# A change to a kernel

A Trainium2 kernel in Tile for eight cores. Each change is traced through the code before it is run; then its result is given, and at the end why.

## The inputs

From the reference program:

~~~python
kernel_name = 'mk_xattn_seq_d2_seqx_r8_f164f6'
~~~

The reference program's inputs, by name, type and shape, before any split over the cores:

~~~text
x: bfloat16 [8, 256, 160]
ctx_768: bfloat16 [8, 512, 96]
L0_xattn_n1_g: bfloat16 [160]
L0_xattn_n1_b: bfloat16 [160]
L0_xattn_q1: bfloat16 [160, 160]
L0_xattn_k1: bfloat16 [160, 160]
L0_xattn_v1: bfloat16 [160, 160]
L0_xattn_o1_w: bfloat16 [160, 160]
L0_xattn_o1_b: bfloat16 [160]
L0_xattn_n2_g: bfloat16 [160]
L0_xattn_n2_b: bfloat16 [160]
L0_xattn_q2: bfloat16 [160, 160]
L0_xattn_k2: bfloat16 [96, 160]
L0_xattn_v2: bfloat16 [96, 160]
L0_xattn_o2_w: bfloat16 [160, 160]
L0_xattn_o2_b: bfloat16 [160]
L0_xattn_n3_g: bfloat16 [160]
L0_xattn_n3_b: bfloat16 [160]
L0_xattn_ff_w1: bfloat16 [160, 1280]
L0_xattn_ff_b1: bfloat16 [1280]
L0_xattn_ff_w2: bfloat16 [640, 160]
L0_xattn_ff_b2: bfloat16 [160]
L1_xattn_Wq: bfloat16 [160, 160]
L1_xattn_Wk: bfloat16 [96, 160]
L1_xattn_Wv: bfloat16 [96, 160]
L1_xattn_Wq_ca: bfloat16 [4, 160]
L1_xattn_Wk_ca: bfloat16 [96, 160]
L1_xattn_Wv_ca: bfloat16 [96, 160]
L1_xattn_Wout: bfloat16 [160, 160]
L1_xattn_b_out: bfloat16 [160]
~~~

## The kernel

This version passes the check below. Parts that the changes do not touch are left out, as marked.

~~~python
from concourse import mybir
import concourse.bass as bass
BF = mybir.dt.bfloat16
F32 = mybir.dt.float32
I32 = mybir.dt.int32
ACTF = mybir.ActivationFunctionType
ALU = mybir.AluOpType
AX = mybir.AxisListType
ET = mybir.EngineType
def input_shard_spec():
    b = ("core_a", "core_b", "hbm")
    return {"x": (b, None, None), "ctx_768": (b, None, None)}
def kernel(tc, ins, outs):
    nc = tc.nc
    out = outs[0]
    L0 = lambda n: ins["L0_xattn_" + n]
    L1 = lambda n: ins["L1_xattn_" + n]
    S8 = 8.0 ** -0.5
    S20 = 20.0 ** -0.5
    G = nc.gpsimd
    V = nc.vector
    A = nc.scalar
    with (
        tc.tile_pool(name="sb", bufs=1) as sb,
        tc.tile_pool(name="pp", bufs=4) as pp,
        tc.psum_pool(name="ps", bufs=1) as psp,
    ):
        def T(name, shape, dt=BF):
            return sb.tile(shape, dt, name=name)
        cnt = [0, 0]
        def PB(bank, shape, dt=F32):
            cnt[0] += 1
            return psp.tile(shape, dt, name="b%d_%d" % (bank, cnt[0]), offset=2048 * bank)
        def MS(shape, dt=F32):
            return PB(7, shape, dt)
        def AV(shape=(128, 512), dt=F32):
            return PB(6, list(shape), dt)
        def SC():
            cnt[1] ^= 1
            return PB(3 - 3 * cnt[1], [128, 3, 512])
        def mm(o, l, r, start=True, stop=True, **kw):
            nc.tensor.matmul(o, l, r, start=start, stop=stop, **kw)
        with tc.manual_schedule(engines={ET.PE, ET.DVE, ET.Activation, ET.Pool}):
            def wload(name, src, bias=None):
                t = T(name, [81 if bias is not None else 80, 2, src.shape[1]])
                SP.dma_start(out=t[0:80], in_=src.rearrange("(k p) n -> p k n", p=80))
                if bias is not None:
                    SP.dma_start(out=t[80:81, 1, :], in_=bias.rearrange("(o n) -> o n", o=1))
                return t
            def gbload(n):
                t = T(n + "gb_b", [80, 2, 2])
                with nc.allow_non_contiguous_dma(reason="tiny"):
                    SP.dma_start(out=t[:, 0, :], in_=L0(n + "_g").rearrange("(k p) -> p k", p=80))
                    SP.dma_start(out=t[:, 1, :], in_=L0(n + "_b").rearrange("(k p) -> p k", p=80))
                return t, T(n + "gb", [80, 2, 2], F32)
            def load(name, src):
                t = T(name, list(src.shape))
                SP.dma_start(out=t[:], in_=src[:, :])
                return t
            SP = nc.sync
# ... lines 61 to 106 left out
            V.tensor_scalar(mask[:], lid[:], plf[:, 0:1], None, ALU.is_equal)
            def ln_stats(xin, n):
                st = T("st" + n, [128, 6], F32)
                mv = T("mv" + n, [128, 2], F32)
                rs = T("rs" + n, [128, 1], F32)
                V.bn_stats(st[:], xin)
                V.bn_aggr(mv[:], st[:])
                V.tensor_scalar(rs[:], mv[:, 1:2], 1e-5, None, ALU.add)
                G.tensor_tensor(rs[:], rs[:], nhalf[:], ALU.pow)
                return mv, rs
            def ln_norm(xin, n, mv, rs):
                xn = T("xn" + n, [128, 160])
                V.tensor_scalar(xn[:], xin, mv[:, 0:1], rs[:, 0:1], ALU.subtract, ALU.mult)
                return xn
            def transp80(src, pt, ident_n=128):
                for k in range(2):
                    nc.tensor.transpose(pt[:, k, :], src[:, 80 * k:80 * k + 80], ident[:ident_n, :ident_n])
            def ln_hT(xn, gb, hT, cols, banks):
                if len(banks) == 1:
                    pt = PB(banks[0], [80, 2, 128], BF)
                    ps = [pt[:, 0, :], pt[:, 1, :]]
                else:
                    ps = [PB(bk, [80, 128], BF)[:] for bk in banks]
                for k in range(2):
                    nc.tensor.transpose(ps[k], xn[:, 80 * k:80 * k + 80], ident[:])
                for k in range(2):
                    if k < len(banks) - 1:
                        A.activation(hT[0:80, k, cols], ps[k], ACTF.Identity, bias=gb[:, 1, k:k + 1], scale=gb[:, 0, k:k + 1])
                    else:
                        V.tensor_scalar(hT[0:80, k, cols], ps[k], gb[:, 0, k:k + 1], gb[:, 1, k:k + 1], ALU.mult, ALU.add)
            reps = {}
            def rep(w, name):
                r = T(name, [80, 2, 4, 32])
                G.tensor_copy(r[:], w[0:80, :, None, 128:160].to_broadcast([80, 2, 4, 32]))
                reps[id(w)] = r
            def wblk(w, k, blk):
                if blk == 0:
                    return w[0:80, k, 0:128]
                return reps[id(w)][:, k].rearrange("p a b -> p (a b)")
            def projT(ps, w, blk, hT, cols):
                for k in range(2):
                    mm(ps, wblk(w, k, blk), hT[0:80, k, cols], start=(k == 0), stop=(k == 1))
            def qmask(ps, dst):
                V.tensor_tensor(dst, ps[:, None, :].to_broadcast([128, 4, 128]),
                                mask[:, :, None].to_broadcast([128, 4, 128]), ALU.mult)
# ... lines 152 to 186 left out
            cnt[1] = 1
            def front():
                ps = MS([128, 256])
                projT(ps[:], k1, 1, h1T, slice(0, 256))
                V.tensor_copy(kT1[:, 1, :], ps[:])
                ps = AV([128, 320])
                for jt in range(2):
                    for k in range(2):
                        mm(ps[:, 160 * jt:160 * jt + 160], h1T[:, k, 128 * jt:128 * jt + 128], v1[0:80, k, :], start=(k == 0), stop=(k == 1))
                V.tensor_copy(va1[:, :, :, 0:8], ps[:].rearrange("p (t h d) -> p t h d", t=2, d=8))
            def rest1():
                for blk in range(2):
                    ps = MS([128, 128])
                    projT(ps[:], q1, blk, h1T, h1)
                    qmask(ps[:], qm1[1][:, blk])
                    yield 1
                ps = MS([128, 512])
                mm(ps[:], k2r[:].rearrange("p a b -> p (a b)"), ctxT[:])
                V.tensor_copy(kT2[:, 1, :], ps[:])
                yield 1
                for c in range(2):
                    ps = MS([128, 320])
                    for t in range(2):
                        mm(ps[:, 160 * t:160 * t + 160], ctxT[:, 128 * (2 * c + t):128 * (2 * c + t) + 128], v2[:])
                    V.tensor_copy(va2[:, 2 * c:2 * c + 2, :, 0:8], ps[:].rearrange("p (t h d) -> p t h d", t=2, d=8))
                    if c == 0:
                        yield 1
            class Att:
                def __init__(self, units, smat, avmat, scale, fin):
                    self.units, self.smat, self.avmat, self.scale, self.fin = units, smat, avmat, scale, fin
                    self.av, self.first = None, True
            tasks = []
            def spawn(gen, at=None):
                try:
                    t = [gen, next(gen), at is not None]
                    tasks.insert(len(tasks) if at is None else at, t)
                except StopIteration:
                    pass
            def step(t):
                try:
                    t[1] = next(t[0])
                except StopIteration:
                    tasks.remove(t)
            def pull():
                free, ran = True, False
                for i, t in enumerate(list(tasks)):
                    if t[1] > 0:
                        t[1] -= 1
                        if i == 0 and t[1] < 2:
                            free = False
                    elif free and not ran:
                        step(t)
                        ran = True
            def lazy(gen):
                yield 0
                yield from gen
            def finish(t):
                while t in tasks:
                    step(t)
            def finish_all():
                while tasks:
                    step(tasks[0])
            def groups_of(a):
                gs = [a.units[i:i + 3] for i in range(0, len(a.units), 3)]
                return [Group(a, us, i == len(gs) - 1) for i, us in enumerate(gs)]
            class Group:
                def __init__(self, a, us, last):
                    self.a, self.us, self.last = a, us, last
                def scores(self):
                    self.sc = SC()
                    for s, u in enumerate(self.us):
                        self.a.smat(u, self.sc[:, s, :])
                def consume(self):
                    self.p = pp.tile([128, 3, 512], BF, name="p")
                    m = len(self.us)
                    A.activation(self.p[:, 0:m, :], self.sc[:, 0:m, :], ACTF.Exp, scale=self.a.scale)
                def post(self):
                    a = self.a
                    if a.av is None:
                        a.av = AV([128, 512], F32)
                    for s, u in enumerate(self.us):
                        a.avmat(u, self.p[:, s, :], a)
                    if self.last:
                        spawn(a.fin(a.av), sum(t[2] for t in tasks))
            def stream(items, pre=None, hooks={}):
                n = len(items)
                for it in items[0:2]:
                    it.scores()
                if pre:
                    pre()
                for g, it in enumerate(items):
                    it.consume()
                    last = getattr(it, "last", False)
                    if last:
                        it.post()
                    if g + 2 < n:
                        items[g + 2].scores()
                    if not last and not (g + 1 < n and getattr(items[g + 1], "last", False)):
                        pull()
                    if not last:
                        it.post()
                    if g < n - 1:
                        pull()
                    if g in hooks:
                        hooks[g]()
            def attn8(qm, kT, va, njt, fin):
                units = []
                for kk in range(njt):
                    units += [(rg, kk, rg, 0) for rg in range(4)]
                units += [(4, jt, jt % 4, 1) for jt in range(njt)]
                def smat(u, o):
                    g, jt, rg, blk = u
                    r = slice(32 * rg, 32 * rg + 32)
                    mm(o, kT[r, blk, 128 * jt:128 * jt + 128], qm[r, blk, :, :].rearrange("p a b -> p (a b)"))
                def avmat(u, p, a):
                    g, jt, rg, blk = u
                    for lh in range(4):
                        h = 4 * g + lh
                        mm(a.av[:, 9 * h:9 * h + 9], p[:, 128 * lh:128 * lh + 128], va[:, jt, h, :],
                           start=a.first, stop=True, skip_group_check=True)
                        a.first = False
                return Att(units, smat, avmat, S8, fin)
            def norm(av, H, d, n, P=128):
                a3 = av[:P, 0:H * (d + 1)].rearrange("p (h e) -> p h e", e=d + 1)
                rl = T("rl" + n, [P, H], F32)
                V.reciprocal(rl[:], a3[:, :, d])
                o = T("on" + n, [P, H, d])
                V.tensor_tensor(o[:], a3[:, :, 0:d], rl[:, :, None].to_broadcast([P, H, d]), ALU.mult)
                return o[:].rearrange("p h e -> p (h e)")
            oTs = {}
            for n in ("10", "11", "20", "21", "30", "31"):
                oTs[n] = T("oT" + n, [81, 2, 128])
                G.memset(oTs[n][64:81, 1, :], 1.0)
            def otrans(o, n):
                pt = MS([80, 2, 128], BF)
                transp80(o, pt)
                V.tensor_copy(oTs[n][0:80], pt[:])
                return oTs[n]
            def oproj(oT, w, res, xo):
                ps = MS([128, 160])
                mm(ps[:], oT[0:80, 0, :], w[0:80, 0, :], True, False)
                mm(ps[:], oT[0:81, 1, :], w[0:81, 1, :], False, True)
                V.tensor_tensor(xo, ps[:], res, ALU.add)
            def chain(av, n, w, res, xo, gb, gbb, hT, banks):
                o = norm(av, 20, 8, n)
                yield 1
                oT = otrans(o, n)
                yield 0
                oproj(oT, w, res, xo)
                mv, rs = ln_stats(xo, n + "n")
                if gbb is not None:
                    V.tensor_copy(gb[:], gbb[:])
                yield 3
                xn = ln_norm(xo, n + "n", mv, rs)
                ln_hT(xn, gb, hT, slice(0, 128), banks)
                yield 0
            x1 = [T("x1%d" % h, [128, 160], F32) for h in range(2)]
            x2 = [T("x2%d" % h, [128, 160], F32) for h in range(2)]
            x3 = [T("x3%d" % h, [128, 160], F32) for h in range(2)]
            h2T = [T("h2T%d" % h, [80, 2, 128]) for h in range(2)]
            qm2 = [T("qm2%d" % h, [128, 2, 4, 128]) for h in range(2)]
            h3T = [T("h3T%d" % h, [81, 2, 128]) for h in range(2)]
            for h in range(2):
                G.memset(h3T[h][64:81, 1, :], 1.0)
            rep(q2, "q2r")
            chain1_ready = []
            def chain1(hf):
                def f(av):
                    yield from chain(av, "1%d" % hf, o1, x[:, hf, :], x1[hf][:], gb2, gb2b if hf == 0 else None, h2T[hf], ((7, 2), (7,))[hf])
                    for blk in range(2):
                        ps = MS([128, 128])
                        projT(ps[:], q2, blk, h2T[hf], slice(0, 128))
                        qmask(ps[:], qm2[hf][:, blk])
                        if blk == 0:
                            chain1_ready.append(hf)
                            yield 1
                return f
            def chain2(hf):
                def f(av):
                    yield from chain(av, "2%d" % hf, o2, x1[hf][:], x2[hf][:], gb3, gb3b if hf == 0 else None, h3T[hf], ((7,), (7, 5))[hf])
                return f
            spawn_rest = lambda: (front(), spawn(lazy(rest1())))
            stream([g for hf in range(2) for g in groups_of(attn8(qm1[hf], kT1, va1, 2, chain1(hf)))], pre=spawn_rest)
            while len(tasks) > 2:
                step(tasks[-1])
            while not chain1_ready:
                step(tasks[0])
            G.memset(b2z[:], 0.0)
            SP.dma_start(out=b2z[80:81, :], in_=L0("ff_b2").rearrange("(o n) -> o n", o=1))
            def gap20(w, name, rows):
                g = T(name, [rows, 8, 32])
                G.memset(g[:], 0.0)
                G.tensor_copy(g[:, :, 0:20], w[:].rearrange("p (h d) -> p h d", d=20))
                return g[:].rearrange("p h e -> p (h e)")
            kT3 = T("kT3", [128, 2, 512])
            wkg = gap20(wk, "wkg", 96)
            sel = T("sel", [80, 4, 32])
            G.memset(sel[:], 0.0)
            G.affine_select(out=sel[:], in_=sel[:], compare_op=ALU.not_equal, fill=1.0, base=0,
                            pattern=[[-20, 4], [-1, 32]], channel_multiplier=1)
            G.memset(sel[:, :, 20:32], 0.0)
            E = T("E", [96, 2, 128])
# ... lines 389 to 399 left out
            wqg = T("wqg", [128, 2, 8, 32])
            G.memset(wqg[:], 0.0)
            xg = T("xg", [128, 2, 8, 32])
            G.memset(xg[:], 0.0)
# ... lines 404 to 409 left out
            Mt = T("Mt", [80, 2, 32])
            Nt = T("Nt", [32, 160])
            wqcag = gap20(wqca, "wqcag", 4)
            caT = ctxT[:].rearrange("p (t j) -> p t j", j=128)[:, :, 127]
            def prepare():
                for blk in range(2):
                    ps = MS([128, 512])
                    mm(ps[:], wkg[:, 128 * blk:128 * blk + 128], ctxT[:])
                    V.tensor_copy(kT3[:, blk, :], ps[:])
                    yield 1
                for c in range(2):
                    ps = MS([128, 320])
                    for t in range(2):
                        mm(ps[:, 160 * t:160 * t + 160], ctxT[:, 128 * (2 * c + t):128 * (2 * c + t) + 128], wv[:])
                    V.tensor_copy(va3[:, 2 * c:2 * c + 2, :, 0:20], ps[:].rearrange("p (t h d) -> p t h d", t=2, d=20))
                    yield 1
                ps = MS([128, 320])
                for blk in range(2):
                    mm(ps[:, 160 * blk:160 * blk + 160], sel[:].rearrange("p a b -> p (a b)"), wq[:, blk, :])
                V.tensor_copy(wqg[:, :, :, 0:20], ps[:].rearrange("p (b h d) -> p b h d", b=2, d=20))
                yield 1
                ps = MS([96, 256])
                mm(ps[:], ca[:], wqcag)
                V.tensor_scalar(qcn[:].rearrange("p h e -> p (h e)"), ps[:], S20, None, ALU.mult)
                yield 1
                pt = MS([80, 2, 160], BF)
                for a in range(2):
                    for b in range(2):
                        nc.tensor.transpose(pt[:, a, 80 * b:80 * b + 80], wq[:, b, 80 * a:80 * a + 80], ident[:80, :80])
                V.tensor_copy(wqT[:], pt[:])
                yield 1
                pt = MS([128, 2, 96], BF)
                for blk in range(2):
                    nc.tensor.transpose(pt[:, blk, :], qcn[:, 4 * blk:4 * blk + 4, :].rearrange("p h e -> p (h e)"), ident[:96, :96])
                V.tensor_copy(qcT[:], pt[:])
                yield 1
                ps = MS([80, 2, 2, 4])
                for i, w in enumerate((wkca, wvca)):
                    for k in range(2):
                        mm(ps[:, i, k, :], w[:, 80 * k:80 * k + 80], caT)
                for i, dst in enumerate((kb, vb)):
                    V.tensor_tensor(dst[:], ps[:, i, :, None, :].to_broadcast([80, 2, 8, 4]),
                                    hmask[:, :, :, None].to_broadcast([80, 2, 8, 4]), ALU.mult)
                yield 1
                ps = MS([80, 512])
                for b in range(2):
                    for a in range(2):
                        mm(ps[:, 32 * b:32 * b + 32], wqT[:, a, 80 * b:80 * b + 80], kb[:, a, :, :].rearrange("p h t -> p (h t)"), start=(a == 0), stop=(a == 1))
                for a in range(2):
                    mm(ps[0:32, 64:224], vb[:, a, :, :].rearrange("p h t -> p (h t)"), wo[0:80, a, :], start=(a == 0), stop=(a == 1))
                V.tensor_scalar(Mt[:].rearrange("p a n -> p (a n)"), ps[:, 0:64], S20, None, ALU.mult)
                V.tensor_copy(Nt[:], ps[0:32, 64:224])
            FFB = ((0, 5), (1, 6), (2, 7), (3, 8), (4, 9), (5, 4), (8, 0), (9, 1), (10, 2), (11, 3))
            def ff1(hf, sc, lo, hi):
                for o, f in FFB[lo:hi]:
                    d = sc[:, o // 4, 128 * (o % 4):128 * (o % 4) + 128]
                    mm(d, w1[0:80, 0, 128 * f:128 * f + 128], h3T[hf][0:80, 0, :], True, False)
                    mm(d, w1[0:81, 1, 128 * f:128 * f + 128], h3T[hf][0:81, 1, :], False, True)
            ge = [T("ge%d" % h, [128, 640]) for h in range(2)]
            ff = [T("ff%d" % h, [128, 640]) for h in range(2)]
            def ffgelu(hf, sc):
                A.activation(ge[hf][:], sc[:].rearrange("p a b -> p (a b)")[:, 0:640], ACTF.Gelu)
            def ffmult(hf, sc):
                V.tensor_tensor(ff[hf][:, 0:512], sc[:, 2, :], ge[hf][:, 0:512], ALU.mult)
                V.tensor_tensor(ff[hf][:, 512:640], sc[:, 1, 128:256], ge[hf][:, 512:640], ALU.mult)
            xgT = T("xgT", [128, 2, 256])
            qT3 = T("qT3", [128, 2, 256])
            mnx = [T("mnx%d" % h, [96, 2, 4], F32) for h in range(2)]
            def ff2(hf):
                ps = AV([128, 160], F32)
                mm(ps[:], h3T[hf][0:81, 1, :], b2z[:], True, False)
                for f in range(5):
                    mm(ps[:], ff[hf][:, 128 * f:128 * f + 128], w2[:, f, :], start=False, stop=(f == 4))
                V.tensor_tensor(xg[:, hf, :, 0:20], ps[:].rearrange("p (h d) -> p h d", d=20),
                                x2[hf][:].rearrange("p (h d) -> p h d", d=20), ALU.add)
                return ps
            def xfinal(hf, ps):
                V.tensor_tensor(x3[hf][:], ps[:], x2[hf][:], ALU.add)
            def xtrans(hf):
                cols = slice(128 * hf, 128 * hf + 128)
                pt = MS([128, 2, 128], BF)
                for blk in range(2):
                    nc.tensor.transpose(pt[:, blk, :], xg[:, hf, 4 * blk:4 * blk + 4, :].rearrange("p h e -> p (h e)"), ident[:])
                V.tensor_copy(xgT[:, :, cols], pt[:])
            def qproj3(hf):
                cols = slice(128 * hf, 128 * hf + 128)
                ps = MS([128, 2, 128])
                for cb in range(2):
                    for rb in range(2):
                        mm(ps[:, cb, :], wqg[:, rb, 4 * cb:4 * cb + 4, :].rearrange("p h e -> p (h e)"), xgT[:, rb, cols],
                           start=(rb == 0), stop=(rb == 1))
                V.tensor_copy(qT3[:, :, cols], ps[:])
            class CaMax:
                def __init__(self, hf, before=None, after=None):
                    self.hf, self.before, self.after = hf, before, after
                def scores(self):
                    if self.before:
                        self.before()
                    cols = slice(128 * self.hf, 128 * self.hf + 128)
                    self.sc = SC()
                    self.ps = MS([96, 256])
                    for blk in range(2):
                        for lh in range(4):
                            r = slice(32 * lh, 32 * lh + 32)
                            d = self.sc[0:96, lh, 128 * blk:128 * blk + 128] if lh < 3 else self.ps[:, 128 * blk:128 * blk + 128]
                            mm(d, qcT[r, blk, :], xgT[r, blk, cols])
                    m = mnx[self.hf]
                    V.tensor_reduce(m[:, :, 0:3].rearrange("p b l -> p l b"), self.sc[0:96, :, 0:256].rearrange("p l (b j) -> p l b j", b=2),
                                    AX.X, ALU.max, negate=True)
                    V.tensor_reduce(m[:, :, 3], self.ps[:].rearrange("p (b j) -> p b j", b=2), AX.X, ALU.max, negate=True)
                    if self.after:
                        self.after()
                def consume(self):
                    pass
                def post(self):
                    pass
            scA = []
            def early_ff():
                scA.append(SC())
                ff1(0, scA[0], 0, 2)
            spawn(lazy(prepare()))
            stream([g for hf in range(2) for g in groups_of(attn8(qm2[hf], kT2, va2, 4, chain2(hf)))], hooks={12: early_ff})
            while len(tasks) > 1:
                step(tasks[-1] if not tasks[-1][2] else tasks[0])
            cB = tasks[0]
            scA = scA[0]
            ff1(0, scA, 2, 6)
            ffgelu(0, scA)
            step(cB)
            ff1(0, scA, 6, 10)
            step(cB)
            ffmult(0, scA)
            step(cB)
            ps = ff2(0)
            finish(cB)
            xfinal(0, ps)
            scB = SC()
            ff1(1, scB, 0, 6)
            ffgelu(1, scB)
            xtrans(0)
            ff1(1, scB, 6, 10)
            qproj3(0)
            ffmult(1, scB)
            CaMax(0).scores()
            ps = ff2(1)
            p2T = T("p2T", [32, 256])
            qcm = T("qcm", [128, 2, 96])
            def ca_query():
                V.tensor_tensor(qcn[:, :, 20:21], mnx[0][:].rearrange("p b l -> p (b l)")[:, :, None],
                                mnx[1][:].rearrange("p b l -> p (b l)")[:, :, None], ALU.min)
                pt = MS([128, 2, 96], BF)
                for blk in range(2):
                    nc.tensor.transpose(pt[:, blk, :], qcn[:, 4 * blk:4 * blk + 4, :].rearrange("p h e -> p (h e)"), ident[:96, :96])
                V.tensor_copy(qcm[:], pt[:])
            ca_av = []
            class CaGroup:
                def __init__(self, hs, first):
                    self.hs, self.first = hs, first
                def scores(self):
                    self.sc = SC()
                    for blk in range(2):
                        for jt in range(2):
                            for s, lh in enumerate(self.hs):
                                r = slice(32 * lh, 32 * lh + 32)
                                c = 96 * (2 * blk + jt)
                                mm(self.sc[:, s, c:c + 96], xgT[r, blk, 128 * jt:128 * jt + 128], qcm[r, blk, :])
                def consume(self):
                    m = len(self.hs)
                    self.p = pp.tile([128, 3, 512], BF, name="p")
                    A.activation(self.p[:, 0:m, 0:384], self.sc[:, 0:m, 0:384], ACTF.Exp)
                def post(self):
                    first = self.first
                    if first:
                        ca_av.append(MS([96, 512]))
                    av = ca_av[0]
                    for s, lh in enumerate(self.hs):
                        for blk in range(2):
                            h = 4 * blk + lh
                            for jt in range(2):
                                c = 96 * (2 * blk + jt)
                                mm(av[0:96, 21 * h:21 * h + 21], self.p[:, s, c:c + 96], xg[:, jt, h, 0:21],
                                   start=first, stop=True, skip_group_check=True)
                                first = False
                    if not self.first:
                        spawn(ca_tail(), 0)
            def ca_tail():
                c1 = norm(ca_av[0], 8, 20, "ca", 96)
                yield 0
                pt = MS([80, 2, 96], BF)
                transp80(c1, pt, 96)
                c1T = T("c1T", [80, 2, 96])
                V.tensor_copy(c1T[:], pt[:])
                yield 0
                p2s = MS([96, 8, 4])
                for k in range(2):
                    mm(p2s[:].rearrange("p h t -> p (h t)"), c1T[:, k, :], Mt[:, k, :], start=(k == 0), stop=(k == 1))
                mx = T("mx", [96, 8], F32)
                V.tensor_reduce(mx[:], p2s[:], AX.X, ALU.max)
                sd = T("sd", [96, 8, 4], F32)
                V.tensor_tensor(sd[:], p2s[:], mx[:, :, None].to_broadcast([96, 8, 4]), ALU.subtract)
                pe = T("pe", [96, 8, 4], F32)
                A.activation(pe[:], sd[:], ACTF.Exp)
                sm = T("sm", [96, 8], F32)
                V.tensor_reduce(sm[:], pe[:], AX.X, ALU.add)
                rsm = T("rsm", [96, 8], F32)
                V.reciprocal(rsm[:], sm[:])
                p2 = T("p2", [96, 8, 4])
                V.tensor_tensor(p2[:], pe[:], rsm[:, :, None].to_broadcast([96, 8, 4]), ALU.mult)
                yield 1
                pq = MS([32, 256])
                mm(pq[:], p2[:].rearrange("p h t -> p (h t)"), E[:].rearrange("p h j -> p (h j)"))
                V.tensor_copy(p2T[:], pq[:])
            mine = T("mine", [128, 2, 160])
            def attn20(hf, fin):
                cols = slice(128 * hf, 128 * hf + 128)
                def smat(h, o):
                    r = slice(32 * (h % 4), 32 * (h % 4) + 32)
                    for jt in range(4):
                        mm(o[:, 128 * jt:128 * jt + 128], kT3[r, h // 4, 128 * jt:128 * jt + 128], qT3[r, h // 4, cols])
                def avmat(h, p, a):
                    for jt in range(4):
                        mm(a.av[:, 21 * h:21 * h + 21], p[0:127, 128 * jt:128 * jt + 128], va3[0:127, jt, h, :],
                           start=a.first, stop=True, skip_group_check=True)
                        a.first = False
                return Att(list(range(8)), smat, avmat, S20, fin)
            def fin3(hf):
                def f(av):
                    o = norm(av, 8, 20, "3%d" % hf)
                    yield 0
                    oT = otrans(o, "3%d" % hf)
                    yield 0
                    if hf == 0:
                        oproj(oT, wo, x3[0][:], x3[0][:])
                    else:
                        po = MS([128, 160])
                        mm(po[:], oT[0:80, 0, :], wo[0:80, 0, :], True, False)
                        mm(po[:], oT[0:81, 1, :], wo[0:81, 1, :], False, False)
                        mm(po[:], p2T[:, 128:256], Nt[:], False, True)
                        V.tensor_tensor(mine[:, 1, :], po[:], x3[1][:], ALU.add)
                return f
            gA, gB = [groups_of(attn20(hf, fin3(hf))) for hf in range(2)]
            smax = CaMax(1, lambda: (xtrans(1), xfinal(1, ps)), lambda: qproj3(1))
            c0, c1 = CaGroup((0, 1, 2), True), CaGroup((3,), False)
            c0s = c0.scores
            c0.scores = lambda: (ca_query(), c0s())
            stream([gA[0], smax, gA[1], gA[2], c0, c1] + gB)
            while len(tasks) > 1:
                step(tasks[-1])
            pa = AV([128, 160], F32)
            mm(pa[:], p2T[:, 0:128], Nt[:])
            V.tensor_tensor(mine[:, 0, :], pa[:], x3[0][:], ALU.add)
            finish_all()
        every = T("every", [128, 8, 320])
        with tc.collective(replica_groups=[list(range(8))], shared_outs=[every[:]], sems=1) as cc:
            (recv,) = cc.sems
            inc = cc.remote_dma_broadcast_einops(every[:], mine[:].rearrange("p h d -> p (h d)"), remote_sem=recv,
                                                 repeat="R p f -> S p R f")
            cc.wait_inc(recv, inc, acquire=[every[:]])
        nc.sync.dma_start(out=out[:, :, :].rearrange("r (p h) d -> p r (h d)", h=2), in_=every[:])
~~~

## The check

Each version is built for the chip and then run in the instruction-level simulator with its race detector on. The run must end, and the outputs must be finite and agree with the reference within bounds. A version can fail by a data race, a semaphore race, a deadlock, NaN or inf, wrong values, a read of memory that it has not written, or a refusal by the build. The simulator fills memory that was never written with NaN and refuses most reads of bytes that still belong to an earlier tile. Tile gives a tile its slot at its first write; tiles of one tag take their slots in the order in which the code first writes them, while other ready work may be reordered; a deadlock over slots is found when the kernel is built.

## Change 1, to the kernel above

~~~diff
--- before.py
+++ after.py
@@ -220,6 +220,7 @@
                 try:
                     t = [gen, next(gen), at is not None]
                     tasks.insert(len(tasks) if at is None else at, t)
+                    return t
                 except StopIteration:
                     pass
             def step(t):
@@ -285,7 +286,7 @@
                         pull()
                     if not last:
                         it.post()
-                    if g < n - 1:
+                    if g < n - 1 and not (getattr(items[g + 1], "last", False)):
                         pull()
                     if g in hooks:
                         hooks[g]()
@@ -313,64 +314,7 @@
                 o = T("on" + n, [P, H, d])
                 V.tensor_tensor(o[:], a3[:, :, 0:d], rl[:, :, None].to_broadcast([P, H, d]), ALU.mult)
                 return o[:].rearrange("p h e -> p (h e)")
-            oTs = {}
-            for n in ("10", "11", "20", "21", "30", "31"):
-                oTs[n] = T("oT" + n, [81, 2, 128])
-                G.memset(oTs[n][64:81, 1, :], 1.0)
-            def otrans(o, n):
-                pt = MS([80, 2, 128], BF)
-                transp80(o, pt)
-                V.tensor_copy(oTs[n][0:80], pt[:])
-                return oTs[n]
-            def oproj(oT, w, res, xo):
-                ps = MS([128, 160])
-                mm(ps[:], oT[0:80, 0, :], w[0:80, 0, :], True, False)
-                mm(ps[:], oT[0:81, 1, :], w[0:81, 1, :], False, True)
-                V.tensor_tensor(xo, ps[:], res, ALU.add)
-            def chain(av, n, w, res, xo, gb, gbb, hT, banks):
-                o = norm(av, 20, 8, n)
-                yield 1
-                oT = otrans(o, n)
-                yield 0
-                oproj(oT, w, res, xo)
-                mv, rs = ln_stats(xo, n + "n")
-                if gbb is not None:
-                    V.tensor_copy(gb[:], gbb[:])
-                yield 3
-                xn = ln_norm(xo, n + "n", mv, rs)
-                ln_hT(xn, gb, hT, slice(0, 128), banks)
-                yield 0
-            x1 = [T("x1%d" % h, [128, 160], F32) for h in range(2)]
-            x2 = [T("x2%d" % h, [128, 160], F32) for h in range(2)]
-            x3 = [T("x3%d" % h, [128, 160], F32) for h in range(2)]
-            h2T = [T("h2T%d" % h, [80, 2, 128]) for h in range(2)]
-            qm2 = [T("qm2%d" % h, [128, 2, 4, 128]) for h in range(2)]
-            h3T = [T("h3T%d" % h, [81, 2, 128]) for h in range(2)]
-            for h in range(2):
-                G.memset(h3T[h][64:81, 1, :], 1.0)
             rep(q2, "q2r")
-            chain1_ready = []
-            def chain1(hf):
-                def f(av):
-                    yield from chain(av, "1%d" % hf, o1, x[:, hf, :], x1[hf][:], gb2, gb2b if hf == 0 else None, h2T[hf], ((7, 2), (7,))[hf])
-                    for blk in range(2):
-                        ps = MS([128, 128])
-                        projT(ps[:], q2, blk, h2T[hf], slice(0, 128))
-                        qmask(ps[:], qm2[hf][:, blk])
-                        if blk == 0:
-                            chain1_ready.append(hf)
-                            yield 1
-                return f
-            def chain2(hf):
-                def f(av):
-                    yield from chain(av, "2%d" % hf, o2, x1[hf][:], x2[hf][:], gb3, gb3b if hf == 0 else None, h3T[hf], ((7,), (7, 5))[hf])
-                return f
-            spawn_rest = lambda: (front(), spawn(lazy(rest1())))
-            stream([g for hf in range(2) for g in groups_of(attn8(qm1[hf], kT1, va1, 2, chain1(hf)))], pre=spawn_rest)
-            while len(tasks) > 2:
-                step(tasks[-1])
-            while not chain1_ready:
-                step(tasks[0])
             G.memset(b2z[:], 0.0)
             SP.dma_start(out=b2z[80:81, :], in_=L0("ff_b2").rearrange("(o n) -> o n", o=1))
             def gap20(w, name, rows):
@@ -411,23 +355,83 @@
             Nt = T("Nt", [32, 160])
             wqcag = gap20(wqca, "wqcag", 4)
             caT = ctxT[:].rearrange("p (t j) -> p t j", j=128)[:, :, 127]
+            oTs = {}
+            for n in ("10", "11", "20", "21", "30", "31"):
+                oTs[n] = T("oT" + n, [81, 2, 128])
+                G.memset(oTs[n][64:81, 1, :], 1.0)
+            def otrans(o, n):
+                pt = MS([80, 2, 128], BF)
+                transp80(o, pt)
+                V.tensor_copy(oTs[n][0:80], pt[:])
+                return oTs[n]
+            def oproj(oT, w, res, xo):
+                ps = MS([128, 160])
+                mm(ps[:], oT[0:80, 0, :], w[0:80, 0, :], True, False)
+                mm(ps[:], oT[0:81, 1, :], w[0:81, 1, :], False, True)
+                V.tensor_tensor(xo, ps[:], res, ALU.add)
+            def chain(av, n, w, res, xo, gb, gbb, hT, banks, lazily=False):
+                if lazily:
+                    yield 0
+                o = norm(av, 20, 8, n)
+                yield 1
+                oT = otrans(o, n)
+                yield 0
+                oproj(oT, w, res, xo)
+                mv, rs = ln_stats(xo, n + "n")
+                if gbb is not None:
+                    V.tensor_copy(gb[:], gbb[:])
+                yield 3
+                xn = ln_norm(xo, n + "n", mv, rs)
+                ln_hT(xn, gb, hT, slice(0, 128), banks)
+                yield 0
+            x1 = [T("x1%d" % h, [128, 160], F32) for h in range(2)]
+            x2 = [T("x2%d" % h, [128, 160], F32) for h in range(2)]
+            x3 = [T("x3%d" % h, [128, 160], F32) for h in range(2)]
+            h2T = [T("h2T%d" % h, [80, 2, 128]) for h in range(2)]
+            qm2 = [T("qm2%d" % h, [128, 2, 4, 128]) for h in range(2)]
+            h3T = [T("h3T%d" % h, [81, 2, 128]) for h in range(2)]
+            for h in range(2):
+                G.memset(h3T[h][64:81, 1, :], 1.0)
+            chain1_ready = []
+            def chain1(hf):
+                def f(av):
+                    yield from chain(av, "1%d" % hf, o1, x[:, hf, :], x1[hf][:], gb2, gb2b if hf == 0 else None, h2T[hf], ((7, 2), (7,))[hf], hf == 1)
+                    for blk in range(2):
+                        ps = MS([128, 128])
+                        projT(ps[:], q2, blk, h2T[hf], slice(0, 128))
+                        qmask(ps[:], qm2[hf][:, blk])
+                        if blk == 0:
+                            chain1_ready.append(hf)
+                            yield 1
+                return f
+            def chain2(hf):
+                def f(av):
+                    yield from chain(av, "2%d" % hf, o2, x1[hf][:], x2[hf][:], gb3, gb3b if hf == 0 else None, h3T[hf], ((7,), (7, 5))[hf])
+                return f
+            spawn_rest = lambda: (front(), spawn(lazy(rest1())))
+            stream([g for hf in range(2) for g in groups_of(attn8(qm1[hf], kT1, va1, 2, chain1(hf)))], pre=spawn_rest)
+            cA, cB = [t for t in tasks if t[2]]
+            for t in [t for t in tasks if not t[2]]:
+                finish(t)
+            pks = [PB(b, [128, 512]) for b in (0, 1)]
+            pvs = [PB(b, [128, 320]) for b in (3, 4)]
+            pw = PB(5, [128, 320])
+            for blk in range(2):
+                mm(pks[blk][:], wkg[:, 128 * blk:128 * blk + 128], ctxT[:])
+            for t in range(4):
+                mm(pvs[t // 2][:, 160 * (t % 2):160 * (t % 2) + 160], ctxT[:, 128 * t:128 * t + 128], wv[:])
+            for blk in range(2):
+                A.copy(kT3[:, blk, :], pks[blk][:])
+            A.copy(va3[:, 0:2, :, 0:20], pvs[0][:].rearrange("p (t h d) -> p t h d", t=2, d=20))
+            step(cA)
+            A.copy(va3[:, 2:4, :, 0:20], pvs[1][:].rearrange("p (t h d) -> p t h d", t=2, d=20))
+            for blk in range(2):
+                mm(pw[:, 160 * blk:160 * blk + 160], sel[:].rearrange("p a b -> p (a b)"), wq[:, blk, :])
+            A.copy(wqg[:, :, :, 0:20], pw[:].rearrange("p (b h d) -> p b h d", b=2, d=20))
+            step(cA)
+            step(cB)
+            cnt[1] = 0
             def prepare():
-                for blk in range(2):
-                    ps = MS([128, 512])
-                    mm(ps[:], wkg[:, 128 * blk:128 * blk + 128], ctxT[:])
-                    V.tensor_copy(kT3[:, blk, :], ps[:])
-                    yield 1
-                for c in range(2):
-                    ps = MS([128, 320])
-                    for t in range(2):
-                        mm(ps[:, 160 * t:160 * t + 160], ctxT[:, 128 * (2 * c + t):128 * (2 * c + t) + 128], wv[:])
-                    V.tensor_copy(va3[:, 2 * c:2 * c + 2, :, 0:20], ps[:].rearrange("p (t h d) -> p t h d", t=2, d=20))
-                    yield 1
-                ps = MS([128, 320])
-                for blk in range(2):
-                    mm(ps[:, 160 * blk:160 * blk + 160], sel[:].rearrange("p a b -> p (a b)"), wq[:, blk, :])
-                V.tensor_copy(wqg[:, :, :, 0:20], ps[:].rearrange("p (b h d) -> p b h d", b=2, d=20))
-                yield 1
                 ps = MS([96, 256])
                 mm(ps[:], ca[:], wqcag)
                 V.tensor_scalar(qcn[:].rearrange("p h e -> p (h e)"), ps[:], S20, None, ALU.mult)
@@ -459,38 +463,42 @@
                     mm(ps[0:32, 64:224], vb[:, a, :, :].rearrange("p h t -> p (h t)"), wo[0:80, a, :], start=(a == 0), stop=(a == 1))
                 V.tensor_scalar(Mt[:].rearrange("p a n -> p (a n)"), ps[:, 0:64], S20, None, ALU.mult)
                 V.tensor_copy(Nt[:], ps[0:32, 64:224])
-            FFB = ((0, 5), (1, 6), (2, 7), (3, 8), (4, 9), (5, 4), (8, 0), (9, 1), (10, 2), (11, 3))
-            def ff1(hf, sc, lo, hi):
-                for o, f in FFB[lo:hi]:
-                    d = sc[:, o // 4, 128 * (o % 4):128 * (o % 4) + 128]
-                    mm(d, w1[0:80, 0, 128 * f:128 * f + 128], h3T[hf][0:80, 0, :], True, False)
-                    mm(d, w1[0:81, 1, 128 * f:128 * f + 128], h3T[hf][0:81, 1, :], False, True)
-            ge = [T("ge%d" % h, [128, 640]) for h in range(2)]
-            ff = [T("ff%d" % h, [128, 640]) for h in range(2)]
-            def ffgelu(hf, sc):
-                A.activation(ge[hf][:], sc[:].rearrange("p a b -> p (a b)")[:, 0:640], ACTF.Gelu)
-            def ffmult(hf, sc):
-                V.tensor_tensor(ff[hf][:, 0:512], sc[:, 2, :], ge[hf][:, 0:512], ALU.mult)
-                V.tensor_tensor(ff[hf][:, 512:640], sc[:, 1, 128:256], ge[hf][:, 512:640], ALU.mult)
+            class FF1:
+                def __init__(self, hf, bank):
+                    self.hf, self.g, self.a = hf, PB(bank, [128, 2, 512]), PB(bank + 2, [128, 512])
+                    self.ge, self.ff = T("ge%d" % hf, [128, 640]), T("ff%d" % hf, [128, 640])
+                def mms(self, lo, hi):
+                    gf = self.g[:].rearrange("p a b -> p (a b)")
+                    for i in range(lo, hi):
+                        f = (5, 6, 7, 8, 9, 4, 0, 1, 2, 3)[i]
+                        d = gf[:, 128 * i:128 * i + 128] if i < 6 else self.a[:, 128 * (i - 6):128 * (i - 6) + 128]
+                        h = h3T[self.hf]
+                        mm(d, w1[0:80, 0, 128 * f:128 * f + 128], h[0:80, 0, :], True, False)
+                        mm(d, w1[0:81, 1, 128 * f:128 * f + 128], h[0:81, 1, :], False, True)
+                def gelu(self):
+                    A.activation(self.ge[:], self.g[:].rearrange("p a b -> p (a b)")[:, 0:640], ACTF.Gelu)
+                def mult(self):
+                    V.tensor_tensor(self.ff[:, 0:512], self.a[:], self.ge[:, 0:512], ALU.mult)
+                    V.tensor_tensor(self.ff[:, 512:640], self.g[:, 1, 128:256], self.ge[:, 512:640], ALU.mult)
             xgT = T("xgT", [128, 2, 256])
             qT3 = T("qT3", [128, 2, 256])
             mnx = [T("mnx%d" % h, [96, 2, 4], F32) for h in range(2)]
-            def ff2(hf):
+            def ff2(hf, ff):
                 ps = AV([128, 160], F32)
                 mm(ps[:], h3T[hf][0:81, 1, :], b2z[:], True, False)
                 for f in range(5):
-                    mm(ps[:], ff[hf][:, 128 * f:128 * f + 128], w2[:, f, :], start=False, stop=(f == 4))
+                    mm(ps[:], ff[:, 128 * f:128 * f + 128], w2[:, f, :], start=False, stop=(f == 4))
                 V.tensor_tensor(xg[:, hf, :, 0:20], ps[:].rearrange("p (h d) -> p h d", d=20),
                                 x2[hf][:].rearrange("p (h d) -> p h d", d=20), ALU.add)
                 return ps
             def xfinal(hf, ps):
                 V.tensor_tensor(x3[hf][:], ps[:], x2[hf][:], ALU.add)
-            def xtrans(hf):
+            def xtrans(hf, bank=7):
                 cols = slice(128 * hf, 128 * hf + 128)
-                pt = MS([128, 2, 128], BF)
+                pt = PB(bank, [128, 2, 128], BF)
                 for blk in range(2):
                     nc.tensor.transpose(pt[:, blk, :], xg[:, hf, 4 * blk:4 * blk + 4, :].rearrange("p h e -> p (h e)"), ident[:])
-                V.tensor_copy(xgT[:, :, cols], pt[:])
+                (A.copy if hf == 0 else V.tensor_copy)(xgT[:, :, cols], pt[:])
             def qproj3(hf):
                 cols = slice(128 * hf, 128 * hf + 128)
                 ps = MS([128, 2, 128])
@@ -500,58 +508,61 @@
                            start=(rb == 0), stop=(rb == 1))
                 V.tensor_copy(qT3[:, :, cols], ps[:])
             class CaMax:
-                def __init__(self, hf, before=None, after=None):
-                    self.hf, self.before, self.after = hf, before, after
+                def __init__(self, hf, banks, before=None, after=None):
+                    self.hf, self.banks, self.before, self.after = hf, banks, before, after
                 def scores(self):
                     if self.before:
                         self.before()
                     cols = slice(128 * self.hf, 128 * self.hf + 128)
-                    self.sc = SC()
-                    self.ps = MS([96, 256])
+                    sc = PB(self.banks[0], [128, 3, 512])
+                    ps = PB(self.banks[1], [96, 256])
                     for blk in range(2):
                         for lh in range(4):
                             r = slice(32 * lh, 32 * lh + 32)
-                            d = self.sc[0:96, lh, 128 * blk:128 * blk + 128] if lh < 3 else self.ps[:, 128 * blk:128 * blk + 128]
+                            d = sc[0:96, lh, 128 * blk:128 * blk + 128] if lh < 3 else ps[:, 128 * blk:128 * blk + 128]
                             mm(d, qcT[r, blk, :], xgT[r, blk, cols])
                     m = mnx[self.hf]
-                    V.tensor_reduce(m[:, :, 0:3].rearrange("p b l -> p l b"), self.sc[0:96, :, 0:256].rearrange("p l (b j) -> p l b j", b=2),
+                    V.tensor_reduce(m[:, :, 0:3].rearrange("p b l -> p l b"), sc[0:96, :, 0:256].rearrange("p l (b j) -> p l b j", b=2),
                                     AX.X, ALU.max, negate=True)
-                    V.tensor_reduce(m[:, :, 3], self.ps[:].rearrange("p (b j) -> p b j", b=2), AX.X, ALU.max, negate=True)
+                    V.tensor_reduce(m[:, :, 3], ps[:].rearrange("p (b j) -> p b j", b=2), AX.X, ALU.max, negate=True)
                     if self.after:
                         self.after()
                 def consume(self):
-                    pass
+                    cnt[1] ^= 1
                 def post(self):
                     pass
-            scA = []
+            fA = []
             def early_ff():
-                scA.append(SC())
-                ff1(0, scA[0], 0, 2)
+                fA.append(FF1(0, 3 - 3 * (1 - cnt[1])))
+                fA[0].mms(0, 2)
             spawn(lazy(prepare()))
             stream([g for hf in range(2) for g in groups_of(attn8(qm2[hf], kT2, va2, 4, chain2(hf)))], hooks={12: early_ff})
-            while len(tasks) > 1:
-                step(tasks[-1] if not tasks[-1][2] else tasks[0])
+            for t in [t for t in tasks if not t[2]]:
+                finish(t)
             cB = tasks[0]
-            scA = scA[0]
-            ff1(0, scA, 2, 6)
-            ffgelu(0, scA)
+            fA = fA[0]
+            lo = 3 - 3 * (1 - cnt[1])
+            fA.mms(2, 6)
+            fA.gelu()
             step(cB)
-            ff1(0, scA, 6, 10)
+            fA.mms(6, 10)
             step(cB)
-            ffmult(0, scA)
+            fA.mult()
             step(cB)
-            ps = ff2(0)
+            ps = ff2(0, fA.ff)
+            xfinal(0, ps)
             finish(cB)
-            xfinal(0, ps)
-            scB = SC()
-            ff1(1, scB, 0, 6)
-            ffgelu(1, scB)
-            xtrans(0)
-            ff1(1, scB, 6, 10)
+            xtrans(0, lo)
+            fB = FF1(1, 3 - lo)
+            fB.mms(0, 3)
+            CaMax(0, (lo, 6)).scores()
             qproj3(0)
-            ffmult(1, scB)
-            CaMax(0).scores()
-            ps = ff2(1)
+            fB.mms(3, 6)
+            fB.gelu()
+            fB.mms(6, 10)
+            fB.mult()
+            ps = ff2(1, fB.ff)
+            cnt[1] = (0 if lo == 0 else 1)
             p2T = T("p2T", [32, 256])
             qcm = T("qcm", [128, 2, 96])
             def ca_query():
@@ -591,7 +602,7 @@
                                    start=first, stop=True, skip_group_check=True)
                                 first = False
                     if not self.first:
-                        spawn(ca_tail(), 0)
+                        ca_av.append(spawn(ca_tail(), 0))
             def ca_tail():
                 c1 = norm(ca_av[0], 8, 20, "ca", 96)
                 yield 0
@@ -637,28 +648,27 @@
                     o = norm(av, 8, 20, "3%d" % hf)
                     yield 0
                     oT = otrans(o, "3%d" % hf)
-                    yield 0
                     if hf == 0:
+                        yield 0
                         oproj(oT, wo, x3[0][:], x3[0][:])
-                    else:
-                        po = MS([128, 160])
-                        mm(po[:], oT[0:80, 0, :], wo[0:80, 0, :], True, False)
-                        mm(po[:], oT[0:81, 1, :], wo[0:81, 1, :], False, False)
-                        mm(po[:], p2T[:, 128:256], Nt[:], False, True)
-                        V.tensor_tensor(mine[:, 1, :], po[:], x3[1][:], ALU.add)
                 return f
             gA, gB = [groups_of(attn20(hf, fin3(hf))) for hf in range(2)]
-            smax = CaMax(1, lambda: (xtrans(1), xfinal(1, ps)), lambda: qproj3(1))
+            smax = CaMax(1, (3 - lo, 7), lambda: (xtrans(1), xfinal(1, ps)), lambda: qproj3(1))
             c0, c1 = CaGroup((0, 1, 2), True), CaGroup((3,), False)
             c0s = c0.scores
             c0.scores = lambda: (ca_query(), c0s())
             stream([gA[0], smax, gA[1], gA[2], c0, c1] + gB)
-            while len(tasks) > 1:
-                step(tasks[-1])
-            pa = AV([128, 160], F32)
+            while tasks:
+                for t in list(tasks):
+                    step(t)
+            pa, po = PB(0, [128, 160]), PB(1, [128, 160])
+            oT = oTs["31"]
+            mm(po[:], oT[0:80, 0, :], wo[0:80, 0, :], True, False)
+            mm(po[:], oT[0:81, 1, :], wo[0:81, 1, :], False, False)
             mm(pa[:], p2T[:, 0:128], Nt[:])
+            mm(po[:], p2T[:, 128:256], Nt[:], False, True)
             V.tensor_tensor(mine[:, 0, :], pa[:], x3[0][:], ALU.add)
-            finish_all()
+            V.tensor_tensor(mine[:, 1, :], po[:], x3[1][:], ALU.add)
         every = T("every", [128, 8, 320])
         with tc.collective(replica_groups=[list(range(8))], shared_outs=[every[:]], sems=1) as cc:
             (recv,) = cc.sems
~~~

### Trace

1. Hunks in order.
- `spawn` returns its task.
- `stream`: the second pull is skipped before a `last` item.
- `oTs`, `chain`, `chain1`, `chain2` and stream 1 move below the gap20/`sel`/`E`/`wqg`/`xg` setup. `chain` gains `lazily`.
- After stream 1: `cA, cB` are unpacked; K3, V3 and `wqg` products go to banks 0, 1, 3, 4, 5, evacuated by `A.copy`; `cnt[1] = 0`.
- `prepare` loses those parts.
- `FF1` replaces `ff1`/`ffgelu`/`ffmult` with two tiles, `bank` (2 banks) and `bank + 2`.
- `xtrans` takes a bank, and hf 0 uses `A.copy`.
- `CaMax` takes explicit banks and toggles `cnt[1]` in `consume`.
- FF tail reordered; `ca_av` gets a second entry; `fin3(1)` stops after `otrans`; the last products use banks 0 and 1.

2. Does `cA, cB = [t for t in tasks if t[2]]` find exactly two? njt=2 gives 10 units, 4 groups, so 8 items with last at 3 and 7. `rest1` is R.
- g=0: pull runs R segment 1 (R=1), second pull R=0.
- g=1: R segment 2, then R=0. Both q1 blocks now precede `items[4].scores()`.
- g=2: both pulls are skipped.
- g=3: chain1(0) is spawned after `norm`, counter 1; pull makes it 0 and frees nothing else.
- g=4: otrans, then oproj and stats (counter 3).
- g=5: counter 2 and R segment 3; then counter 1.
- g=6: no pull.
- g=7: chain1(1) is inserted at index 1, stopped at its lazy `yield 0`.
Tasks are [cA, cB, R], so the unpack gets two. `finish` then runs R's two va2 segments.

3. Are the new PSUM tiles over dead bytes? `cnt[1]` started at 1, so items alternated bank 3, 0, ..., and items 6 and 7 held 3-5 and 0-2. Both exps are emitted before `pks`, `pvs`, `pw`. `step(cA)` runs `ln_hT` with banks (7, 2); bank 2 belongs only to item 7's consumed tile. The second `step(cA)` writes `qm2[0][:, 0]`. `step(cB)` runs `norm`, reading the bank 6 accumulator before stream 2 first writes a new one. The `A.copy` operands are PSUM to SBUF on ScalarE, which the Trainium skill's PSUM page allows. `wkg`, `sel` and `wqg` are set up above. Lines 389-399 and 404-409 are left out, so their content is not judged.

4. Is any qm2 block read before it is written? njt=4 gives 20 units and 7 groups per half; block 1 of half 0 is first read by item 5 (scored at g=3), half 1 block 0 by item 7 (g=5), half 1 block 1 by item 12 (g=10). Tasks start [cA(1), cB(1), P(0)].
- g=0: counters fall to 0; the second pull runs cA's last block.
- g=1: cB otrans, oproj (3).
- g=2: counter 2 and P1; counter 1.
- g=3: 0; then cB `ln_hT`.
- g=4: cB writes `qm2[1][:, 0]`, counter 1, then 0.
- g=5: no pulls; item 7 reads what g=4 wrote.
- g=6: chain2(0) spawns; the pull runs `qm2[1][:, 1]`.
- g=7 to 9: chain2(0) reaches `h3T[0]`, with P2 at g=8.
- g=10, 11: chain2(0) ends, P3 and P4 run.
Each write precedes its first read in code.

5. FF1 banks. `cnt[1]` is 0 after 14 toggles, so `early_ff` takes bank 0, held by item 12, whose exp was just emitted; item 13 holds 3-5. `lo` is 0. Columns: i=0..5 fill `g` to column 768, and i=6..9 fill `a`. Gelu reads 0:640 (f 5-9); f=4 is at 640:768, which is `g[:, 1, 128:256]`. The products pair f0-3 with gates 5-8 and f4 with gate 9. Gelu on banks 0-1 runs beside matmuls into bank 2, so there is no bank clash. chain2(1) uses bank 5 after item 13's exp.

6. FF tail. `xfinal(0, ps)` now precedes CaMax's tile in bank 6, so that tile's reader comes earlier. `xtrans(0, 0)` takes bank 0 after `mult`. CaMax's banks 0-2 follow its copy and `fA.a`'s reader. Row groups lh 0..3 write banks 0, 1, 2, 6, one row group per bank. `fB` uses 3-5, and bank 5's earlier reader is emitted. `ff2(1)` takes bank 6 after both reductions.

7. Does the toggle in `consume` clash in stream 3? `cnt[1]` is 0: gA0 gets bank 0 (count 1); smax gets explicit 3-5, reduced inside `scores`. At g=0 gA1 gets bank 3 (count 0), after the reductions. At g=1 smax's `consume` makes it 1, and gA2 also gets bank 3 (count 0). gA1 is not consumed until g=2. So two live score tiles overlap in code order, with gA1's reader emitted after gA2's writer.

8. Is that a cycle or a wrong read? Tile's release for gA1's tile depends on all its accessors, the exp included, so gA2's first matmul must wait for that exp. ScalarE has exp(gA0), then exp(gA1); the latter needs only gA1's matmuls, earlier on PE, and a `p` buffer. Of four `p` buffers, gA0 and gA1 need two, and older ones are freed by avmats already ahead on PE. No task is pending at g=0 and g=1. Nothing ahead of exp(gA1) needs gA2. It is a stall and not a deadlock, given that PE and ScalarE keep separate orders. The remaining risk is that a fixed-offset overlap is handled otherwise.

9. Rest of stream 3. c0 gets bank 0, c1 bank 3 after gA2's exp, gB0 0, gB1 3, gB2 0; each predecessor is consumed first. Bank 7: `ca_av` accumulates from c0.post (g=4) to c1.post (g=5). A foreign MS write between them would be a PE cycle. fin3(0): norm at g=3, otrans in g=3's pull, oproj in g=4's first pull, finished before c0.post. Between the posts only gB1's scores and empty pulls run. ca_tail: norm at g=5, then the transposes, p2s at g=6 with `yield 1`, then 0; g=7 pulls nothing. The extra entry in `ca_av` is index 1, while only index 0 is read.

10. Tail. Tasks are [ca_tail, fin3(1)]; one pass writes `p2T`, then `oTs["31"]`, and both end. `fin3` remains a generator for hf=1. `pa` (bank 0) and `po` (bank 1) follow gB2's exp; `pa`'s start clears only bank 0, so `po`'s third matmul still adds. `x3[0]` was updated at g=4, `x3[1]` in smax's `before` and it is still valid. Both halves of `mine` are written before the broadcast.

11. Weighing. Initialisation, column maps and the accumulation groups close. The riskiest access is gA2's matmuls into banks 3-5 while gA1's scores await their exp; the release depending on `A.activation(self.p[:, 0:m, :], ...)` closes it as a wait without a cycle. If that release were refused, a deadlock would be first. The forecast is a pass, with a stall at gA2.

Verdict before the run: it passes the check (chance of passing: 72 in 100).

### Result

The version passed the check.

## Why change 1 passed

A near version read memory that it had not written, or went out of bounds:

~~~text
concourse.bass_interp.WorkerFailure: Worker process crashed during simulation: 1 (exit code 1), 2 (exit code 1), 3 (exit code 1), 4 (exit code 1), 5 (exit code 1), 6 (exit code 1), 7 (exit code 1), 8 (exit code 1)
Worker 1 raised RuntimeError: Attempt to read data for sbuf tensor p2T_981 (id: 149) accessed memory that's uninitialized
(The other workers' errors are in this exception's `raised`, and on stderr.)
~~~

From that version to this one:

~~~diff
--- before.py
+++ after.py
@@ -221,4 +221,5 @@
                     t = [gen, next(gen), at is not None]
                     tasks.insert(len(tasks) if at is None else at, t)
+                    return t
                 except StopIteration:
                     pass
@@ -602,5 +603,5 @@
                                 first = False
                     if not self.first:
-                        spawn(ca_tail(), 0)
+                        ca_av.append(spawn(ca_tail(), 0))
             def ca_tail():
                 c1 = norm(ca_av[0], 8, 20, "ca", 96)
@@ -648,13 +649,7 @@
                     yield 0
                     oT = otrans(o, "3%d" % hf)
-                    yield 0
                     if hf == 0:
+                        yield 0
                         oproj(oT, wo, x3[0][:], x3[0][:])
-                    else:
-                        po = MS([128, 160])
-                        mm(po[:], oT[0:80, 0, :], wo[0:80, 0, :], True, False)
-                        mm(po[:], oT[0:81, 1, :], wo[0:81, 1, :], False, False)
-                        mm(po[:], p2T[:, 128:256], Nt[:], False, True)
-                        V.tensor_tensor(mine[:, 1, :], po[:], x3[1][:], ALU.add)
                 return f
             gA, gB = [groups_of(attn20(hf, fin3(hf))) for hf in range(2)]
@@ -664,10 +659,15 @@
             c0.scores = lambda: (ca_query(), c0s())
             stream([gA[0], smax, gA[1], gA[2], c0, c1] + gB)
-            while len(tasks) > 1:
-                step(tasks[-1])
-            pa = AV([128, 160], F32)
+            while tasks:
+                for t in list(tasks):
+                    step(t)
+            pa, po = PB(0, [128, 160]), PB(1, [128, 160])
+            oT = oTs["31"]
+            mm(po[:], oT[0:80, 0, :], wo[0:80, 0, :], True, False)
+            mm(po[:], oT[0:81, 1, :], wo[0:81, 1, :], False, False)
             mm(pa[:], p2T[:, 0:128], Nt[:])
+            mm(po[:], p2T[:, 128:256], Nt[:], False, True)
             V.tensor_tensor(mine[:, 0, :], pa[:], x3[0][:], ALU.add)
-            finish_all()
+            V.tensor_tensor(mine[:, 1, :], po[:], x3[1][:], ALU.add)
         every = T("every", [128, 8, 320])
         with tc.collective(replica_groups=[list(range(8))], shared_outs=[every[:]], sems=1) as cc:
~~~

The tightest place is `p2T`. The new test in `stream` skips the second pull before a `last` item, so at g=7 no pull runs. `ca_tail` has counter 0 after g=6, with only its last segment, which ends in `V.tensor_copy(p2T[:], pq[:])`, outstanding. After g=8 the tasks are [ca_tail, fin3(1)].

The near version kept `while len(tasks) > 1: step(tasks[-1])`. That runs `fin3(1)` to its end, including `mm(po[:], p2T[:, 128:256], Nt[:], False, True)`. The matmul for `pa` follows, and `finish_all()`, which would write `p2T`, comes last. The message names `p2T` as uninitialized; the first reader is likely the `po` matmul, since no instruction is named.

Here `for t in list(tasks): step(t)` steps `ca_tail` first. The `po` product is moved out of `fin3` to after the loop, where the `pa` product already stood, so the write precedes every read in the code. In the kernel before the change, the second pull at g=7 ran that last segment, which protected the old tail.

The deciding rule comes from code and message: dependencies follow emitted order, and an emitted read ahead of its only write sees unwritten bytes.

On a chip. No chip run of this version is shown, and a pass in the simulator leaves that open.

The trace in hindsight. The forecast was right. Steps 9 and 10 decide it: "g=7 pulls nothing" and "one pass writes `p2T`" place the write before `pa` and `po`, though the near failure itself was not foreseen and step 11 ranked gA2's bank above it.

One slip, in step 9: "only gB1's scores and empty pulls run" omits c1's exp, which c1.consume emits between the two posts; it touches no bank 7.

The overlap in steps 7 and 8 recounts correctly: gA1 and gA2 both take bank 3. The pass settles that this builds and runs without deadlock; the stall's length is not run. Step 3 left the unprinted lines unjudged.

To carry over. When a change drops a scheduling call from a loop that emits deferred generator tasks, count which segments remain at the loop's end, and check that the drain order emits each remaining write before its readers.
